# A change to a kernel

A Trainium2 kernel in Tile. Each change is traced through the code before it is run; then its result is given, and at the end why.

## The inputs

From the reference program:

~~~python
kernel_name = 'mk_sandwich_d1_jaxref_r8_37dac5'
~~~

The reference program's inputs, by name, type and shape:

~~~text
L0_attn_x: float32 [2, 1024, 128]
L0_attn_gamma_in: float32 [128]
L0_attn_Wq: float32 [128, 1024]
L0_attn_Wk: float32 [128, 1024]
L0_attn_Wv: float32 [128, 1024]
L0_attn_gnn_w: float32 [2, 64, 64]
L0_attn_gnn_b: float32 [2, 64]
L0_attn_lin_w: float32 [64, 64]
L0_attn_lin_b: float32 [64]
L0_attn_Wo: float32 [1024, 128]
L0_attn_gamma_out: float32 [128]
L0_ffn_wqkv: float32 [2, 128, 1536]
L0_ffn_q_scale: float32 [2, 64]
L0_ffn_k_scale: float32 [2, 64]
L0_ffn_wo: float32 [2, 512, 128]
L0_ffn_ln_g: float32 [2, 128]
L0_ffn_ln_b: float32 [2, 128]
L0_ffn_w1: float32 [2, 128, 682]
L0_ffn_b1: float32 [2, 682]
L0_ffn_w2: float32 [2, 341, 128]
L0_ffn_b2: float32 [2, 128]
~~~

## The kernel

This version passes the check below. Parts that the changes do not touch are left out, as marked.

~~~python
from contextlib import ExitStack
import concourse.bass as bass
import concourse.tile as tile
from concourse import mybir
from concourse.masks import make_identity
# ... lines 6 to 11 stand in the diff
PSUM = bass.MemoryType.PSUM
P = 128
B, N, DIM = 2, 1024, 128
NB = N // P
H1, D = 16, 64
NPAIR = H1 // 2
DEPTH, H2 = 2, 8
INNER = H2 * D
HID = 341
WINDOW = 64
CH = 4
NC_ = NB // CH
TC = CH * P
EPS = 1e-5
NEG = -1e30
HCH = [(0, 128), (128, 128), (256, HID - 256)]
@with_exitstack
def sandwich(
    ctx: ExitStack,
# ... lines 31 to 55 left out
):
    nc = tc.nc
    V, S, G, T = nc.vector, nc.scalar, nc.gpsimd, nc.tensor
    const = ctx.enter_context(tc.tile_pool(name="const", bufs=1))
    small = ctx.enter_context(tc.tile_pool(name="small", bufs=3))
    psS = ctx.enter_context(tc.tile_pool(name="psS", bufs=2, space=PSUM))
    psT = ctx.enter_context(tc.tile_pool(name="psT", bufs=2, space=PSUM))
    psM = ctx.enter_context(tc.tile_pool(name="psM", bufs=2, space=PSUM))
    flip = [0]
    def evac(o, i):
        flip[0] ^= 1
        if flip[0]:
            S.copy(o, i)
        else:
            V.tensor_copy(o, i)
    def bank(pool, name, shape):
        return pool.tile(shape, F32, tag="b", name=name)
    def col(ap):
        return ap.rearrange("(p o) -> p o", o=1)
    def f32(ap):
# ... lines 76 to 83 stand in the diff
    xl = const.tile([P, N], F32R, name="xl")
    x1 = [
# ... lines 86 to 110 stand in the diff
        wp = c1.enter_context(tc.tile_pool(name="wp", bufs=1))
        p1 = c1.enter_context(tc.tile_pool(name="p1", bufs=1))
        p2 = c1.enter_context(tc.tile_pool(name="p2", bufs=2))
        wj = c1.enter_context(tc.tile_pool(name="wj", bufs=1))
        p3 = c1.enter_context(tc.tile_pool(name="p3", bufs=3))
        g_in = wp.tile([P, 1], F32, name="g_in")
        nc.sync.dma_start(g_in, col(gamma_in))
        def weights(name, src, c0, n, k, bufs):
            st = wj.tile([P, n], F32, name=name + "s", bufs=bufs)
            hi = wj.tile([P, n], F32R, name=name + "h", bufs=bufs)
            lo = wj.tile([P, n], F32R, name=name + "l", bufs=bufs)
            nc.sync.dma_start(st, src[:, c0 : c0 + n])
            S.activation(hi, st, AF.Copy, scale=k)
            V.scalar_tensor_tensor(lo, st, k, f32(hi), ALU.mult, ALU.subtract)
            return hi, lo
        def block_diag(name, src):
            t = wp.tile([P, P], F32, name=name)
            G.memset(t, 0.0)
            for e in range(2):
                nc.scalar.dma_start(t[e * D : (e + 1) * D, e * D : (e + 1) * D], src)
# ... lines 131 to 134 left out
        lb = wp.tile([P, 1], F32, name="lb")
# ... lines 136 to 140 left out
        g_out = wp.tile([P, DIM], F32, name="g_out")
        nc.scalar.dma_start(g_out, gamma_out.partition_broadcast(P))
        wo2 = wp.tile([P, NPAIR, DIM], F32, name="wo2_")
        y0 = wp.tile([P, 1], F32, name="y0")
        def out_weights():
            pt = bank(psT, "pt", [P, 4, P])
            T.transpose(pt[:, 0, :], lw, ident)
            lwT = wp.tile([P, P], F32, name="lwT")
            V.tensor_copy(lwT, pt[:, 0, :])
            for g in range(2):
                pw = bank(psM, "pm", [P, 4, P])
                T.matmul(
                    pw.rearrange("p a b -> p (a b)"),
                    lwT,
                    wo_sb[:, g * 4 : g * 4 + 4, :].rearrange("p a b -> p (a b)"),
                    start=True,
                    stop=True,
                )
                V.tensor_copy(wo2[:, g * 4 : g * 4 + 4, :], pw)
            pw = bank(psM, "pm", [P, 512])
            for h in range(NPAIR):
                T.matmul(
                    pw[:, 0:1], wo_sb[:, h, :], lb, start=h == 0, stop=h == NPAIR - 1
# ... lines 164 to 211 stand in the diff
            return 8 * jb + ib if jb < 4 else (7 - jb) * 9 + ib + 1
        count = [0]
        vcur = [None]
        def project(b, hp):
            r = Pair()
            r.b, r.hp = b, hp
            r.Q, r.K1, r.K2 = (
                [p3.tile([P, N], F32R, name=f"{nm_}{e}", tag=nm_) for e in range(2)]
                for nm_ in ("Q", "Kh", "Kl")
            )
            r.LT = [p2.tile([P, 36, P], F32, name=f"LT{e}") for e in range(2)]
            r.Z = p2.tile([P, NB, 2], F32, name="Z")
            r.A = p2.tile([P, NB, 2], F32, name="A")
            def qk(wi, c, hi, lo):
                own = [slice(e * D, (e + 1) * D) for e in range(2)]
                s = slice(c * 512, (c + 1) * 512)
                ps = bank(psM, "pm", [P, 512])
                T.matmul(ps, hi, xh[:, s], start=True, stop=False)
                T.matmul(ps, hi, xl[:, s], start=False, stop=False)
                T.matmul(ps, lo, xh[:, s], start=False, stop=True)
                for e in range(2):
                    o, t = own[e], own[1 - e]
                    if wi == 0:
                        S.copy(r.Q[e][o, s], ps[o, :])
                        V.tensor_tensor(
                            r.Q[e][t, s], ps[o, :], f32(r.Q[e][o, s]), ALU.subtract
                        )
                    else:
                        S.copy(r.K1[e][o, s], ps[o, :])
                        V.tensor_tensor(
                            r.K2[e][o, s], ps[o, :], f32(r.K1[e][o, s]), ALU.subtract
                        )
# ... lines 244 to 251 stand in the diff
                r.V = vcur[0][:, :, (hp % 2) * P : (hp % 2 + 1) * P]
                if hp % 2 == 0:
                    for g in range(NB // 2):
                        pv = bank(psM, "pm", [P, 2, 2 * P])
                        for i in range(2):
                            rows = slice((g * 2 + i) * P, (g * 2 + i + 1) * P)
                            o = pv[:, i, :]
                            T.matmul(o, xh[:, rows], hi, start=True, stop=False)
                            T.matmul(o, xh[:, rows], lo, start=False, stop=False)
                            T.matmul(o, xl[:, rows], hi, start=False, stop=True)
                        evac(vv[:, g * 2 : g * 2 + 2, :], pv)
                        yield
                else:
                    for g in range(NB // 2):
                        yield
                for c in range(2):
                    qk(1, c, *wk_)
                    yield
                    qk(0, c, *wq_)
                    yield
            return r, steps()
        def scores(r, e, ib):
            w = (ib + 1) * P
            ps = bank(psS, "ps_s", [P, 2, 512])
            for c in range((w + 511) // 512):
                n = min(512, w - c * 512)
                s = slice(c * 512, c * 512 + n)
                lhs = r.Q[e][:, ib * P : w]
                T.matmul(ps[:, c, :n], lhs, r.K2[e][:, s], start=True, stop=False)
                T.matmul(ps[:, c, :n], lhs, r.K1[e][:, s], start=False, stop=True)
            flat = ps.rearrange("p a b -> p (a b)")
            dg = flat[:, ib * P : w]
            V.tensor_tensor(dg, dg, masks_sb[:, 2, :], ALU.add)
            nm = small.tile([P, 1], F32, name="nm")
# ... lines 286 to 292 stand in the diff
        def flip_blocks(r, e, ib, ex):
            w = (ib + 1) * P
            junk = p1.tile([P, P], F32, name="junk")
            V.scalar_tensor_tensor(
                junk,
                ex[:, ib * P : w],
                1.0,
                ident,
                ALU.mult,
                ALU.mult,
                accum_out=r.A[:, ib, e : e + 1],
            )
            for j0 in range(0, ib + 1, 4):
# ... lines 306 to 309 left out
                pt = bank(psT, "pt", [P, 4, P])
                for i, j in enumerate(js):
                    T.transpose(pt[:, i, :], ex[:, j * P : (j + 1) * P], ident)
                p0 = pos(js[0], ib)
                st = 8 if j0 == 0 else 9
                evac(r.LT[e][:, p0 : p0 + st * (n - 1) + 1 : st, :], pt[:, :n, :])
        def spread(r, c, F, pv, j0, j1):
            for jb in range(j0, j1):
# ... lines 318 to 320 left out
                for e in range(2):
                    hd = slice(e * D, (e + 1) * D)
                    q0 = pos(jb, i0)
# ... lines 324 to 333 left out
        def graph(r, l, aggT, F, dst, c):
# ... lines 335 to 341 left out
            pg = bank(psM, "pm", [P, 4, P])
# ... lines 343 to 351 left out
        def self_loops(r, c):
            for e in range(2):
                p0, st = (0, 9) if c == 0 else (8, 8)
# ... lines 355 to 364 left out
        def layers(r, before):
# ... lines 366 to 369 left out
            V.reciprocal(r.rdeg, r.rdeg)
            r.oT = []
            r.f1 = p1.tile([P, NB, P], F32, name="f1")
            f0 = p1.tile([P, NB, P], F32, name="f0")
            def attended(c, pv):
                b4 = slice(4 * c, 4 * c + 4)
                oT = p3.tile([P, 512], F32, name="oT")
                r.oT.append(oT)
                evac(oT, pv)
                cv = p2.tile([P, 4, P], F32, name="cv", bufs=1)
                G.tensor_tensor(
                    eh(cv),
                    eh(r.V[:, b4]),
                    oma[:, b4].unsqueeze(3).to_broadcast([P, 4, 2, D]),
                    ALU.mult,
                )
                self_loops(r, c)
                pt = bank(psT, "pt", [P, 4, P])
                for i in range(4):
                    T.transpose(pt[:, i, :], cv[:, i, :], ident)
                aggT = p2.tile([P, 512], F32, name="aggT")
# ... lines 391 to 397 stand in the diff
            yield 0.45
            if before:
                b_graph, b_rest = before
                yield from b_graph()
            graph(r, 0, aggT, r.V, f0, 0)
            gelu(f0, 0)
            yield 0.48
            pv = bank(psM, "pm", [P, 512])
            yield from spread(r, 1, r.V, pv, 0, 3)
            if before:
                yield from b_rest()
            yield from spread(r, 1, r.V, pv, 3, 8)
            aggT = attended(1, pv)
            yield 0.45
            pv = bank(psM, "pm", [P, 512])
            yield from spread(r, 0, f0, pv, 0, 2)
            graph(r, 0, aggT, r.V, f0, 1)
            gelu(f0, 1)
            yield 0.48
            yield from spread(r, 0, f0, pv, 2, 4)
            aggT = p2.tile([P, 512], F32, name="aggT")
            evac(aggT, pv)
            pv = bank(psM, "pm", [P, 512])
            yield from spread(r, 1, f0, pv, 0, 2)
            graph(r, 1, aggT, f0, r.f1, 0)
            yield 0.48
            yield from spread(r, 1, f0, pv, 2, 8)
            aggT = p2.tile([P, 512], F32, name="aggT")
            evac(aggT, pv)
            def last_graph():
# ... lines 428 to 430 left out
                yield 0.48
            def rest():
                for c in range(2):
                    s = slice(c * 512, (c + 1) * 512)
                    pt = bank(psT, "pt", [P, 4, P])
                    for i in range(4):
                        T.transpose(pt[:, i, :], r.f1[:, 4 * c + i, :], ident)
                    fT = p2.tile([P, 512], F32, name="fT")
                    evac(fT, pt.rearrange("p a b -> p (a b)"))
                    yield 0.45
# ... lines 441 to 447 stand in the diff
                        V.tensor_tensor(y, py, y, ALU.add)
# ... lines 449 to 455 stand in the diff
        out_weights()
        order = [(b, hp) for b in range(B) for hp in range(NPAIR)]
        blk_order = [(e, ib) for e in range(2) for ib in (0, 7, 1, 6, 2, 5, 3, 4)]
        pend, last = None, None
        DELAY = 1
        for k, (b, hp) in enumerate(order):
            r = nxt
# ... lines 463 to 477 stand in the diff
                    while done < WORK * spent / 20.6:
                        w = next(pend, None)
                        if w is None:
                            break
                        done += w
            while waiting:
                flip_blocks(*waiting.pop(0))
            if todo:
                for _ in todo:
                    pass
            if pend:
                for _ in pend:
# ... lines 490 to 758 stand in the diff
    "L0_attn_gamma_out", "L0_ffn_wqkv", "L0_ffn_q_scale", "L0_ffn_k_scale", "L0_ffn_wo",
    "L0_ffn_ln_g", "L0_ffn_ln_b", "L0_ffn_w1", "L0_ffn_b1", "L0_ffn_w2", "L0_ffn_b2",
]
_OUTS = [((B, N, DIM), "float32")]
def _constants():
    import numpy as np
    f = np.float32
    i = np.arange(P)[:, None]
    j = np.arange(P)[None, :]
    q = i % WINDOW
    band = (j >= q) & (j <= q + WINDOW)
    first = band & ((i >= WINDOW) | (j >= WINDOW))
    masks = np.stack([np.where(ok, 0.0, NEG) for ok in (band, first, j <= i)], axis=1)
    half = np.arange(0, D, 2, dtype=f)
    inv = f(1.0) / f(10000.0) ** (half / f(D))
    t = np.arange(N, dtype=f)
    fr = (t[:, None] * inv[None, :]).astype(f).astype(np.float64)
    base = (half + f(0.4 * D)) / f(1.4 * D)
    power = (t - N // 2) / f(WINDOW // 2)
    scale = base[None, :].astype(np.float64) ** power[:, None].astype(np.float64)
# ... lines 779 to 781 left out
    rot = np.stack(
# ... lines 783 to 790 left out
    rot = rot.reshape(NB, P, 4, D).transpose(1, 0, 2, 3)
    return np.ascontiguousarray(masks, dtype=f), np.ascontiguousarray(rot, dtype=f)
def kernel(**inputs):
# ... lines 794 to 799 left out
    masks, rot = _constants()
    arrays, args = {}, []
    for name, a in [(n, inputs[n]) for n in _INS] + [("masks", masks), ("rot", rot)]:
        a = _np.ascontiguousarray(a)
        arrays[f"in_{name}_dram"] = a
        args.append(nc.dram_tensor(f"in_{name}_dram", a.shape, _mybir.dt.from_np(a.dtype), kind="ExternalInput").ap())
    for i, (shape, dtype) in enumerate(_OUTS):
        dt = _mybir.dt.from_np(_np.dtype(dtype))
        args.append(nc.dram_tensor(f"out_{i}_dram", shape, dt, kind="ExternalOutput").ap())
# ... lines 809 to 813 left out
~~~

## The check

Each version is built for the chip and then run in the instruction-level simulator with its race detector on. The run must end, and the outputs must be finite and agree with the reference within bounds. A version can fail by a data race, a semaphore race, a deadlock, NaN or inf, wrong values, a read of memory that it has not written, or a refusal by the build. The simulator fills memory that was never written with NaN and refuses most reads of bytes that still belong to an earlier tile. Tile gives a tile its slot at its first write; tiles of one tag take their slots in the order in which the code first writes them, while other ready work may be reordered; a deadlock over slots is found when the kernel is built.

## Change 1, to the kernel above

~~~diff
--- before.py
+++ after.py
@@ -6,6 +6,7 @@
 from concourse._compat import with_exitstack
 F32 = mybir.dt.float32
 F32R = mybir.dt.float32r
+I32 = mybir.dt.int32
 AF = mybir.ActivationFunctionType
 ALU = mybir.AluOpType
 AX = mybir.AxisListType
@@ -76,8 +77,6 @@
         return ap.bitcast(F32)
     ident = const.tile([P, P], F32, name="ident")
     make_identity(nc, ident)
-    eps = const.tile([P, 1], F32, name="eps")
-    V.memset(eps, EPS)
     masks_sb = const.tile([P, 3, P], F32, name="masks_sb")
     nc.sync.dma_start(masks_sb, masks)
     xh = const.tile([P, N], F32R, name="xh")
@@ -86,25 +85,48 @@
         const.tile([P, NB, DIM], F32, name="x1"),
         f32(xh).rearrange("p (t c) -> p t c", t=NB),
     ]
-    yT = [const.tile([P, N], F32, name=f"y{b}") for b in range(B)]
-    xc = [[yT[b][:, c * TC : (c + 1) * TC] for c in range(NC_)] for b in range(B)]
-    def ln_stats(srcs):
+    X = [const.tile([P, NC_, TC + 2], F32, name=f"X{b}") for b in range(B)]
+    lower, upper = slice(0, D), slice(D, P)
+    last_table = [None]
+    def act(*a, **k):
+        i = S.activation(*a, **k).ins
+        if last_table[0] is not None:
+            tc.add_manual_dep(
+                i,
+                last_table[0].name,
+                mybir.DependencyInfo(
+                    mybir.DependencyClass.NoSync, mybir.DependencyReason.DATA
+                ),
+                reason="table order",
+            )
+        last_table[0] = i
+    def rsqrt(y, x, tmp):
+        V.tensor_scalar(tmp.bitcast(I32), x.bitcast(I32), 1, None, ALU.logical_shift_right)
+        V.tensor_scalar(
+            y.bitcast(I32), tmp.bitcast(I32), -1.0, float(0x5F3759DF), ALU.mult, ALU.add
+        )
+        for _ in range(3):
+            V.tensor_tensor(tmp, y, y, ALU.mult)
+            V.scalar_tensor_tensor(tmp, tmp, -0.5, x, ALU.mult, ALU.mult)
+            V.scalar_tensor_tensor(y, tmp, 1.5, y, ALU.add, ALU.mult)
+    def ln_stats(srcs, twice=False):
         n = len(srcs)
         st = small.tile([P, NB, 6], F32, name="st")
         mv = small.tile([P, NB, 2], F32, name="mv")
         for i, s in enumerate(srcs):
             V.bn_stats(st[:, i, :], s)
             V.bn_aggr(mv[:, i, :], st[:, i, :])
-        rs = small.tile([P, NB], F32, name="rs")
-        S.activation(rs[:, :n], mv[:, :n, 1], AF.Sqrt, bias=eps)
-        V.reciprocal(rs[:, :n], rs[:, :n])
-        return mv, rs
-    def ln(dsts, srcs):
-        mv, rs = ln_stats(srcs)
+        va = small.tile([P, 3, NB], F32, name="va")
+        k, e = (1.0 + EPS, EPS * EPS) if twice else (1.0, EPS)
+        V.tensor_scalar(va[:, 0, :n], mv[:, :n, 1], k, e, ALU.mult, ALU.add)
+        rsqrt(va[:, 1, :n], va[:, 0, :n], va[:, 2, :n])
+        return mv, va[:, 1]
+    def scaled(dst, src, mv, rs, i):
+        V.tensor_scalar(dst, src, mv[:, i, 0:1], rs[:, i : i + 1], ALU.subtract, ALU.mult)
+    def ln(dsts, srcs, twice=False):
+        mv, rs = ln_stats(srcs, twice)
         for i, (d, s) in enumerate(zip(dsts, srcs)):
-            V.tensor_scalar(
-                d, s, mv[:, i, 0:1], rs[:, i : i + 1], ALU.subtract, ALU.mult
-            )
+            scaled(d, s, mv, rs, i)
     def blocks(t):
         return [t[:, i, :] for i in range(t.shape[1])]
     with ExitStack() as c1:
@@ -164,48 +186,58 @@
                 )
             V.tensor_copy(y0, pw[:, 0:1])
         def head(b):
-            t = p3.tile([P, NB, DIM], F32, name="lnx", tag="ex")
-            for i in range(2):
-                s = slice(i * 4, i * 4 + 4)
+            for g in range(NB // 4):
+                t = p3.tile([P, NB, DIM], F32, name="lnx", tag="ex")[:, :4, :]
                 nc.sync.dma_start(
-                    t[:, s, :], x[b, i * 512 : i * 512 + 512].rearrange("(t p) c -> p t c", p=P)
-                )
-            ln(blocks(t), blocks(t))
-            ln(blocks(t), blocks(t))
-            for g in range(NB // 4):
+                    t, x[b, g * 512 : g * 512 + 512].rearrange("(t p) c -> p t c", p=P)
+                )
+                mv, rs = ln_stats(blocks(t), twice=True)
+                yield
+                for i in range(4):
+                    scaled(t[:, i, :], t[:, i, :], mv, rs, i)
                 s = slice(g * 512, (g + 1) * 512)
                 pt = bank(psT, "pt", [P, 4, P])
                 for i in range(4):
-                    T.transpose(pt[:, i, :], t[:, g * 4 + i, :], ident)
+                    T.transpose(pt[:, i, :], t[:, i, :], ident)
                 flat = pt.rearrange("p a b -> p (a b)")
                 S.activation(xh[:, s], flat, AF.Copy, scale=g_in)
                 V.scalar_tensor_tensor(
                     xl[:, s], flat, g_in, f32(xh[:, s]), ALU.mult, ALU.subtract
                 )
+                yield
         def tail(b):
-            y = p3.tile([P, NB, DIM], F32, name="yb", tag="ex")
             for g in range(NB // 4):
+                y = p3.tile([P, NB, DIM], F32, name="yb", tag="ex")
+                t, y = y[:, 4:, :], y[:, :4, :]
+                rows = slice(g * 512, g * 512 + 512)
+                nc.sync.dma_start(t, x[b, rows].rearrange("(t p) c -> p t c", p=P))
                 pt = bank(psT, "pt", [P, 4, P])
                 for i in range(4):
-                    r = slice((g * 4 + i) * P, (g * 4 + i + 1) * P)
-                    T.transpose(pt[:, i, :], yT[b][:, r], ident)
-                S.copy(y[:, g * 4 : g * 4 + 4, :], pt)
-            ln(blocks(y), blocks(y))
-            G.tensor_tensor(
-                y, y, g_out.unsqueeze(1).to_broadcast([P, NB, DIM]), ALU.mult
-            )
-            ln(blocks(y), blocks(y))
-            t = p3.tile([P, NB, DIM], F32, name="xb", tag="ex")
-            nc.sync.dma_start(t, x[b].rearrange("(t p) c -> p t c", p=P))
-            G.tensor_tensor(y, t, y, ALU.add)
-            nc.sync.dma_start(x1[b], y)
-            t = p3.tile([P, NB, DIM], F32, name="lnx1", tag="ex")
-            ln(blocks(t), blocks(y))
-            for c in range(NC_):
+                    T.transpose(pt[:, i, :], X[b][:, g, i * P : (i + 1) * P], ident)
+                mv, rs = ln_stats(blocks(pt))
+                for i in range(4):
+                    scaled(y[:, i, :], pt[:, i, :], mv, rs, i)
+                yield
+                G.tensor_tensor(
+                    y, y, g_out.unsqueeze(1).to_broadcast([P, 4, DIM]), ALU.mult
+                )
+                ln(blocks(y), blocks(y))
+                yield
+                G.tensor_tensor(y, t, y, ALU.add)
+                nc.sync.dma_start(x1[b][:, g * 4 : g * 4 + 4, :], y)
+                ln(blocks(t), blocks(y))
+                yield
                 pt = bank(psT, "pt", [P, CH, P])
                 for i in range(CH):
-                    T.transpose(pt[:, i, :], t[:, c * CH + i, :], ident)
-                evac(xc[b][c], pt.rearrange("p a b -> p (a b)"))
+                    T.transpose(pt[:, i, :], t[:, i, :], ident)
+                flat = pt.rearrange("p a b -> p (a b)")
+                S.copy(X[b][lower, g, 0:TC], flat[lower, :])
+                V.tensor_copy(X[b][upper, g, 1 : TC + 1], flat[upper, :])
+                if g == 0:
+                    G.memset(X[b][upper, 0, 0:1], 0.0)
+                else:
+                    V.tensor_copy(X[b][upper, g, 0:1], X[b][upper, g - 1, TC : TC + 1])
+                yield
         class Pair:
             pass
         def pos(jb, ib):
@@ -244,8 +276,8 @@
                         nc.sync.dma_start(f32(r.K1[e][t, s]), f32(r.K1[e][o, s]))
                         nc.sync.dma_start(f32(r.K2[e][t, s]), f32(r.K2[e][o, s]))
             def steps():
-                wq_ = weights("q", Wq, hp * P, P, D**-0.5, 2)
-                wk_ = weights("k", Wk, hp * P, P, 1.0, 2)
+                wq_ = weights("q", Wq, hp * P, P, D**-0.5, 1)
+                wk_ = weights("k", Wk, hp * P, P, 1.0, 1)
                 if hp % 2 == 0:
                     hi, lo = weights("v", Wv, hp * P, 2 * P, 1.0, 1)
                     vv = vcur[0] = p2.tile([P, NB, 2 * P], F32, name="vv")
@@ -286,7 +318,7 @@
             V.tensor_reduce(nm, flat[:, :w], AX.X, ALU.max, negate=True)
             ex = p3.tile([P, N], F32, name="ex", tag="ex")
             z = r.Z[:, ib, e : e + 1]
-            S.activation(ex[:, :w], flat[:, :w], AF.Exp, bias=nm, accum_out=z)
+            act(ex[:, :w], flat[:, :w], AF.Exp, bias=nm, accum_out=z)
             V.reciprocal(z, z)
             G.tensor_scalar(ex[:, :w], ex[:, :w], z, 1.0, ALU.mult, ALU.mult)
             return ex
@@ -391,7 +423,7 @@
                 V.tensor_tensor(aggT, pt.rearrange("p a b -> p (a b)"), oT, ALU.add)
                 return aggT
             def gelu(t, c):
-                S.activation(t[:, 4 * c : 4 * c + 4], t[:, 4 * c : 4 * c + 4], AF.Gelu)
+                act(t[:, 4 * c : 4 * c + 4], t[:, 4 * c : 4 * c + 4], AF.Gelu)
             pv = bank(psM, "pm", [P, 512])
             yield from spread(r, 0, r.V, pv, 0, 4)
             aggT = attended(0, pv)
@@ -441,7 +473,7 @@
                     py = bank(psM, "pm", [P, 512])
                     T.matmul(py, wo_sb[:, r.hp, :], r.oT[c], start=True, stop=False)
                     T.matmul(py, wo2[:, r.hp, :], fT, start=False, stop=True)
-                    y = yT[r.b][:, s]
+                    y = X[r.b][:, c, 0:TC]
                     if r.hp == 0:
                         S.activation(y, py, AF.Identity, bias=y0)
                     else:
@@ -449,7 +481,8 @@
                     yield 1.7
             r.left = (last_graph, rest)
         WORK = 15.4 + 0.9 + 2 + 4.3
-        head(0)
+        for _ in head(0):
+            pass
         nxt, todo = project(0, 0)
         for _ in todo:
             pass
@@ -463,15 +496,20 @@
             done = spent = 0.0
             waiting = []
             todo = None
+            side = None
             if k + 1 < len(order):
-                if hp == NPAIR - 1 and b + 1 < B:
-                    head(b + 1)
                 nxt, todo = project(*order[k + 1])
+                if hp == NPAIR - 1:
+                    side = head(b + 1)
+            if b == 1 and hp == 2:
+                side = tail(0)
             for i, (e, ib) in enumerate(blk_order):
                 waiting.append((r, e, ib, scores(r, e, ib)))
                 if len(waiting) > DELAY:
                     flip_blocks(*waiting.pop(0))
-                if todo and (i in (1, 3, 5, 7) or i in (9, 11, 13, 15)):
+                if side and i % 2 == 0:
+                    next(side, None)
+                if todo and i % 2 and (i > 8 or hp < NPAIR - 1):
                     next(todo, None)
                 spent += 0.3 + 0.22 * (ib + 1)
                 if pend:
@@ -490,269 +528,327 @@
                     pass
             pend = layers(r, last.left if last else None)
             last = r
-            if b == 1 and hp == 1:
-                tail(0)
         for _ in pend:
             pass
         for g in last.left:
             for _ in g():
                 pass
-        tail(1)
+        for _ in tail(1):
+            pass
     wp = ctx.enter_context(tc.tile_pool(name="wp2", bufs=1))
     p1 = ctx.enter_context(tc.tile_pool(name="q1", bufs=1))
     p2 = ctx.enter_context(tc.tile_pool(name="q2", bufs=2))
-    wqkv_sb = [wp.tile([P, 3 * INNER], F32, name=f"wqkv{l}") for l in range(DEPTH)]
-    for l in range(DEPTH):
-        nc.sync.dma_start(wqkv_sb[l], wqkv[l])
-    wo2_sb, w1_sb, w2_sb, lg_sb, lb_sb, b1_sb, b2_sb = ([] for _ in range(7))
-    rot_sb = wp.tile([P, NB, 4, D], F32, name="rot_sb")
-    nc.scalar.dma_start(rot_sb, rot)
-    qs_sb = []
-    for l in range(DEPTH):
-        t = wp.tile([P, 2, D], F32, name=f"qs{l}")
-        nc.scalar.dma_start(t[:, 0, :], q_scale[l].partition_broadcast(P))
-        nc.scalar.dma_start(t[:, 1, :], k_scale[l].partition_broadcast(P))
-        qs_sb.append(t)
-        t = wp.tile([P, INNER // P, DIM], F32, name=f"wo{l}")
-        nc.sync.dma_start(t, wo[l].rearrange("(h p) c -> p h c", p=P))
-        wo2_sb.append(t)
-        t = wp.tile([P, 2 * HID], F32, name=f"w1{l}")
-        nc.sync.dma_start(t, w1[l])
-        w1_sb.append(t)
-        t = wp.tile([P, 3, DIM], F32, name=f"w2{l}")
-        for c, (o, m) in enumerate(HCH):
-            nc.sync.dma_start(t[:m, c, :], w2[l, o : o + m, :])
-        w2_sb.append(t)
-        t = wp.tile([P, 6], F32, name=f"b1{l}")
+    p5 = ctx.enter_context(tc.tile_pool(name="q5", bufs=5))
+    class Layer:
+        pass
+    def load_layer(l):
+        w = Layer()
+        st = p1.tile([P, 3 * INNER], F32, name="wst", tag="m")
+        nc.sync.dma_start(st, wqkv[l])
+        w.tab = p1.tile([P, NB, 2, 2, D], F32, name="tab")
+        nc.scalar.dma_start(w.tab.rearrange("p t a w d -> p t (a w) d"), rot)
+        w.qkv = [wp.tile([P, 3 * INNER], F32R, name=f"wqkv{i}{l}") for i in range(2)]
+        for c in range(3):
+            s = slice(c * INNER, (c + 1) * INNER)
+            S.copy(w.qkv[0][:, s], st[:, s])
+            V.tensor_tensor(w.qkv[1][:, s], st[:, s], f32(w.qkv[0][:, s]), ALU.subtract)
+        qs = p1.tile([P, 2, D], F32, name="qs")
+        nc.scalar.dma_start(qs[:, 0, :], q_scale[l].partition_broadcast(P))
+        nc.scalar.dma_start(qs[:, 1, :], k_scale[l].partition_broadcast(P))
+        h = D // 2
+        for a, o, n in ((0, 0, D), (1, h, h)):
+            for p in range(0, D, n):
+                t = w.tab[:, :, a, :, p : p + n]
+                sc = qs[:, :, (p + o) % D : (p + o) % D + n]
+                G.tensor_tensor(t, t, sc.unsqueeze(1).to_broadcast([P, NB, 2, n]), ALU.mult)
+        w.wo = wp.tile([P, INNER // P, DIM], F32, name=f"wo{l}")
+        nc.sync.dma_start(w.wo, wo[l].rearrange("(h p) c -> p h c", p=P))
+        st1 = p1.tile([P, 2, 3, P], F32, name="w1st", tag="m")
+        G.memset(st1[:, :, 2, HID - 2 * P :], 0.0)
+        nc.sync.dma_start(
+            st1.rearrange("p a b c -> p a (b c)")[:, :, 0:HID],
+            w1[l].rearrange("p (a c) -> p a c", a=2),
+        )
+        lg = small.tile([P, 1], F32, name="lg")
+        lb = small.tile([P, 1], F32, name="lb")
+        nc.scalar.dma_start(lg, col(ln_g[l]))
+        nc.scalar.dma_start(lb, col(ln_b[l]))
+        w.w1 = [wp.tile([P, 2, 3, P], F32R, name=f"w1{i}{l}") for i in range(2)]
+        S.activation(w.w1[0], st1, AF.Copy, scale=lg)
+        V.scalar_tensor_tensor(w.w1[1], st1, lg, f32(w.w1[0]), ALU.mult, ALU.subtract)
+        w.b1 = wp.tile([P, 2, 3], F32, name=f"b1{l}")
+        G.memset(w.b1, 0.0)
         for g in range(2):
             for c, (o, m) in enumerate(HCH):
                 nc.scalar.dma_start(
-                    t[:m, g * 3 + c : g * 3 + c + 1],
-                    col(b1[l, g * HID + o : g * HID + o + m]),
-                )
-        b1_sb.append(t)
-        for lst, src, nm_ in ((lg_sb, ln_g, "lg"), (lb_sb, ln_b, "lb"), (b2_sb, b2, "b2")):
-            t = wp.tile([P, 1], F32, name=f"{nm_}{l}")
-            nc.scalar.dma_start(t, col(src[l]))
-            lst.append(t)
-    def rot_tables(l):
-        t = p1.tile([P, NB, 2, 2, D], F32, name="tab")
-        r4 = rot_sb.rearrange("p t (a w) d -> p t a w d", a=2)
-        qs = qs_sb[l].unsqueeze(1)
-        h = D // 2
-        G.tensor_tensor(
-            t[:, :, 0], r4[:, :, 0], qs.to_broadcast([P, NB, 2, D]), ALU.mult
-        )
-        for a, o in ((0, h), (h, 0)):
-            G.tensor_tensor(
-                t[:, :, 1, :, a : a + h],
-                r4[:, :, 1, :, a : a + h],
-                qs[:, :, :, o : o + h].to_broadcast([P, NB, 2, h]),
+                    w.b1[:m, g, c : c + 1], col(b1[l, g * HID + o : g * HID + o + m])
+                )
+        pb = bank(psM, "pm", [P, 512])
+        for g in range(2):
+            for c in range(3):
+                i = g * 3 + c
+                T.matmul(pb[:, i : i + 1], st1[:, g, c, :], lb, start=True, stop=True)
+        bf = w.b1.rearrange("p a b -> p (a b)")
+        V.tensor_tensor(bf, pb[:, 0:6], bf, ALU.add)
+        w.w2 = wp.tile([P, 3, DIM], F32, name=f"w2{l}")
+        G.memset(w.w2[:, 2, :], 0.0)
+        for c, (o, m) in enumerate(HCH):
+            nc.sync.dma_start(w.w2[:m, c, :], w2[l, o : o + m, :])
+        w.b2 = wp.tile([P, 1], F32, name=f"b2{l}")
+        nc.scalar.dma_start(w.b2, col(b2[l]))
+        return w
+    class Job:
+        pass
+    hd2 = D // 2
+    def begin_a(j):
+        j.hh = p2.tile([P, TC], F32R, name="hh")
+        j.hl = p2.tile([P, TC], F32R, name="hl")
+        S.copy(j.hh, j.X[:, 0:TC])
+        V.tensor_tensor(j.hl, j.X[:, 0:TC], f32(j.hh), ALU.subtract)
+        j.KT = p2.tile([P, 4, WINDOW + TC], F32, name="KT")
+        j.v, j.vo, j.QT, j.raw, j.ss = [], [], [], [], []
+    def project2(j, t):
+        w, c = j.w, j.c
+        cols = slice(t * P, (t + 1) * P)
+        ps = bank(psS, "ps_qk", [P, 2, 512])
+        pv = bank(psM, "pm", [P, INNER])
+        for i, o in enumerate((ps[:, 0, :], ps[:, 1, :], pv)):
+            s = slice(i * INNER, (i + 1) * INNER)
+            T.matmul(o, j.hh[:, cols], w.qkv[0][:, s], start=True, stop=False)
+            T.matmul(o, j.hh[:, cols], w.qkv[1][:, s], start=False, stop=False)
+            T.matmul(o, j.hl[:, cols], w.qkv[0][:, s], start=False, stop=True)
+        raw = p5.tile([P, 2, H2, D], F32, name="raw", bufs=4)
+        j.raw.append(raw)
+        flat = ps.rearrange("p a b -> p (a b)")
+        S.copy(raw.rearrange("p w h d -> p (w h d)"), flat)
+        sq = p2.tile([P, 2 * H2, D], F32, name="sq", tag="t4")
+        S.activation(sq.rearrange("p h d -> p (h d)"), flat, AF.Square)
+        if t % 2 == 0:
+            j.ss.append(small.tile([P, 3, 2, 2 * H2], F32, name="ss", bufs=4))
+        ss = j.ss[t // 2]
+        V.tensor_reduce(ss[:, 0, t % 2], sq, AX.X, ALU.add)
+        v = p5.tile([P, INNER], F32, name="v", bufs=6)
+        vo = p5.tile([P, INNER], F32, name="vo", bufs=6)
+        evac(v, pv)
+        if t == 0 and c == 0:
+            G.memset(vo[:D, :], 0.0)
+        else:
+            before = j.v[-1] if t else j.prev.v[-1]
+            nc.sync.dma_start(vo[:D, :], before[D:P, :])
+        nc.sync.dma_start(vo[D:P, :], v[:D, :])
+        j.v.append(v)
+        j.vo.append(vo)
+        tb = c * CH + t
+        qb = p2.tile([P, 2, H2, D], F32, name="qb", tag="t4")
+        for a, o in ((0, hd2), (hd2, 0)):
+            V.tensor_tensor(
+                qb[:, :, :, a : a + hd2],
+                raw[:, :, :, o : o + hd2],
+                w.tab[:, tb, 1, :, a : a + hd2].unsqueeze(2).to_broadcast([P, 2, H2, hd2]),
                 ALU.mult,
             )
-        return t
-    def shifted(name, cur, prev):
-        t = p2.tile([P, TC], F32, name=name)
-        u = slice(D, P)
-        G.tensor_copy(t[:D, :], cur[:D, :])
-        G.tensor_copy(t[u, 1:TC], cur[u, 0 : TC - 1])
-        if prev is None:
-            G.memset(t[u, 0:1], 0.0)
-        else:
-            G.tensor_copy(t[u, 0:1], prev[u, TC - 1 : TC])
-        return t
-    def chunk(l, b, c, tab, st):
-        cur, prev = xc[b][c], xc[b][c - 1] if c else None
-        hA = shifted("hA", cur, prev)
-        w = wqkv_sb[l]
-        raw = p1.tile([P, CH, 2 * H2, D], F32, name="raw")
-        v = p2.tile([P, CH, INNER], F32, name="v")
-        vo = p1.tile([P, CH, INNER], F32, name="vo")
-        ss = small.tile([P, CH, 2 * H2], F32, name="ss")
-        if c == 0:
-            G.memset(vo[:D, 0, :], 0.0)
-        else:
-            nc.sync.dma_start(vo[:D, 0, :], st["v"][D:P, CH - 1, :])
-        for t in range(CH):
-            lhs = hA[:, t * P : (t + 1) * P]
-            ps = bank(psS, "ps_qk", [P, 2, 512])
-            for i in range(2):
-                T.matmul(
-                    ps[:, i, :], lhs, w[:, i * INNER : (i + 1) * INNER], start=True, stop=True
-                )
-            pv = bank(psM, "pm", [P, INNER])
-            T.matmul(pv, lhs, w[:, 2 * INNER :], start=True, stop=True)
-            S.copy(
-                raw[:, t].rearrange("p h d -> p (h d)"), ps.rearrange("p a b -> p (a b)")
+        G.tensor_tensor(
+            raw, raw, w.tab[:, tb, 0].unsqueeze(2).to_broadcast([P, 2, H2, D]), ALU.mult
+        )
+        G.tensor_tensor(raw, raw, qb, ALU.add)
+        if t % 2:
+            x, y, tmp = (ss[:, i].rearrange("p t h -> p (t h)") for i in range(3))
+            V.tensor_scalar_max(x, x, 1e-24)
+            rsqrt(y, x, tmp)
+    def rn(j, t, i):
+        return j.ss[t // 2][:, 1, t % 2, i * H2 : (i + 1) * H2]
+    def turn(j, t):
+        raw = j.raw[t]
+        G.tensor_tensor(
+            raw[:, 1], raw[:, 1], rn(j, t, 1).unsqueeze(2).to_broadcast([P, H2, D]), ALU.mult
+        )
+        QT = p5.tile([P, 4, P], F32, name="QT", bufs=3)
+        j.QT.append(QT)
+        if t == 0 and j.c == 0:
+            G.memset(j.KT[:, :, 0:WINDOW], 0.0)
+        elif t == 0:
+            G.tensor_copy(j.KT[:, :, 0:WINDOW], j.prev.KT[:, :, TC : TC + WINDOW])
+        k0 = WINDOW + t * P
+        for i, dst in ((0, QT), (1, j.KT[:, :, k0 : k0 + P])):
+            pt = bank(psT, "pt", [P, 4, P])
+            for hp in range(4):
+                T.transpose(
+                    pt[:, hp, :],
+                    raw[:, i, 2 * hp : 2 * hp + 2, :].rearrange("p h d -> p (h d)"),
+                    ident,
+                )
+            evac(dst, pt)
+    def attend(j, t):
+        mask = masks_sb[:, 1 if j.c == 0 and t == 0 else 0, :]
+        ps = bank(psS, "ps_l", [P, 2, 4, P])
+        for hp in range(4):
+            for e in range(2):
+                rows = slice(e * D, (e + 1) * D)
+                for wn in range(2):
+                    q0 = wn * WINDOW
+                    k0 = t * P + q0
+                    T.matmul(
+                        ps[wn * D : (wn + 1) * D, e, hp, :],
+                        j.QT[t][rows, hp, q0 : q0 + WINDOW],
+                        j.KT[rows, hp, k0 : k0 + 2 * WINDOW],
+                        start=True,
+                        stop=True,
+                    )
+        sm = p2.tile([P, 8, P], F32, name="sm")
+        V.tensor_tensor(
+            sm,
+            ps.rearrange("p e h k -> p (e h) k"),
+            mask.unsqueeze(1).to_broadcast([P, 8, P]),
+            ALU.add,
+        )
+        rq = small.tile([P, 2, 4], F32, name="rq8")
+        V.tensor_copy(rq, rn(j, t, 0).rearrange("p (h e) -> p e h", e=2))
+        rq = rq.rearrange("p e h -> p (e h)")
+        nm = small.tile([P, 8], F32, name="nm8")
+        V.tensor_reduce(nm, sm, AX.X, ALU.max, negate=True)
+        V.tensor_tensor(nm, nm, rq, ALU.mult)
+        z = small.tile([P, 8], F32, name="z8")
+        for i in range(8):
+            act(
+                sm[:, i, :],
+                sm[:, i, :],
+                AF.Exp,
+                bias=nm[:, i : i + 1],
+                scale=rq[:, i : i + 1],
+                accum_out=z[:, i : i + 1],
             )
-            evac(v[:, t, :], pv)
-            nc.sync.dma_start(vo[D:P, t, :], v[:D, t, :])
-            if t + 1 < CH:
-                nc.sync.dma_start(vo[:D, t + 1, :], v[D:P, t, :])
-            sq = p2.tile([P, 2 * H2, D], F32, name="sq", tag="t4")
-            G.tensor_tensor(sq, raw[:, t], raw[:, t], ALU.mult)
-            V.tensor_reduce(ss[:, t, :], sq, AX.X, ALU.add)
-        ssf = ss.rearrange("p t h -> p (t h)")
-        V.tensor_scalar_max(ssf, ssf, 1e-24)
-        S.activation(ssf, ssf, AF.Sqrt)
-        V.reciprocal(ssf, ssf)
-        QT = p1.tile([P, 4, TC], F32, name="QT2")
-        KT = p2.tile([P, 4, WINDOW + TC], F32, name="KT2")
-        if c == 0:
-            G.memset(KT[:, :, 0:WINDOW], 0.0)
-        else:
-            G.tensor_copy(KT[:, :, 0:WINDOW], st["KT"][:, :, TC : TC + WINDOW])
-        h = D // 2
-        for t in range(CH):
-            tb = c * CH + t
-            n = raw[:, t]
-            V.tensor_tensor(
-                n, n, ss[:, t, :].unsqueeze(2).to_broadcast([P, 2 * H2, D]), ALU.mult
-            )
-            n4 = n.rearrange("p (w h) d -> p w h d", w=2)
-            qa = p2.tile([P, 2, H2, D], F32, name="qa", tag="t4")
-            qb = p1.tile([P, 2, H2, D], F32, name="qb")
-            G.tensor_tensor(
-                qa, n4, tab[:, tb, 0].unsqueeze(2).to_broadcast([P, 2, H2, D]), ALU.mult
-            )
-            for a, o in ((0, h), (h, 0)):
-                V.tensor_tensor(
-                    qb[:, :, :, a : a + h],
-                    n4[:, :, :, o : o + h],
-                    tab[:, tb, 1, :, a : a + h]
-                    .unsqueeze(2)
-                    .to_broadcast([P, 2, H2, h]),
-                    ALU.mult,
-                )
-            V.tensor_tensor(qa, qa, qb, ALU.add)
-            for i, dst in ((0, QT[:, :, t * P : (t + 1) * P]),
-                           (1, KT[:, :, WINDOW + t * P : WINDOW + (t + 1) * P])):
-                pt = bank(psT, "pt", [P, 4, P])
-                for hp in range(4):
-                    T.transpose(
-                        pt[:, hp, :],
-                        qa[:, i, 2 * hp : 2 * hp + 2, :].rearrange("p h d -> p (h d)"),
-                        ident,
-                    )
-                evac(dst, pt)
-        OT = p1.tile([P, 4, TC], F32, name="OT")
-        for t in range(CH):
-            mask = masks_sb[:, 1 if c == 0 and t == 0 else 0, :]
-            ps = bank(psS, "ps_l", [P, 2, 4, P])
-            for hp in range(4):
-                for e in range(2):
-                    rows = slice(e * D, (e + 1) * D)
-                    for wn in range(2):
-                        q0 = t * P + wn * WINDOW
-                        T.matmul(
-                            ps[wn * D : (wn + 1) * D, e, hp, :],
-                            QT[rows, hp, q0 : q0 + WINDOW],
-                            KT[rows, hp, q0 : q0 + 2 * WINDOW],
-                            start=True,
-                            stop=True,
-                        )
-            sm = p2.tile([P, 8, P], F32, name="sm")
-            V.tensor_tensor(
-                sm,
-                ps.rearrange("p e h k -> p (e h) k"),
-                mask.unsqueeze(1).to_broadcast([P, 8, P]),
-                ALU.add,
-            )
-            nm = small.tile([P, 8], F32, name="nm8")
-            V.tensor_reduce(nm, sm, AX.X, ALU.max, negate=True)
-            z = small.tile([P, 8], F32, name="z8")
-            for i in range(8):
-                S.activation(
-                    sm[:, i, :],
-                    sm[:, i, :],
-                    AF.Exp,
-                    bias=nm[:, i : i + 1],
-                    accum_out=z[:, i : i + 1],
-                )
-            V.reciprocal(z, z)
-            G.tensor_tensor(
-                sm, sm, z.unsqueeze(2).to_broadcast([P, 8, P]), ALU.mult
-            )
-            pT = p2.tile([P, 8, P], F32, name="pT")
-            for g in range(2):
-                pt = bank(psT, "pt", [P, 4, P])
-                for i in range(4):
-                    T.transpose(pt[:, i, :], sm[:, g * 4 + i, :], ident)
-                evac(pT[:, g * 4 : g * 4 + 4, :], pt)
-            po = bank(psM, "pm", [P, 4, P])
-            for hp in range(4):
+        V.reciprocal(z, z)
+        G.tensor_tensor(sm, sm, z.unsqueeze(2).to_broadcast([P, 8, P]), ALU.mult)
+        return sm
+    def attended2(j, t, sm):
+        if t == 0:
+            j.OT = p1.tile([P, 4, TC], F32, name="OT")
+        pT = []
+        for g in range(2):
+            pt = bank(psT, "pt", [P, 4, P])
+            for i in range(4):
+                T.transpose(pt[:, i, :], sm[:, g * 4 + i, :], ident)
+            pT.append(p2.tile([P, 4, P], F32, name="pT", bufs=3))
+            evac(pT[g], pt)
+        po = bank(psM, "pm", [P, 4, P])
+        for hp in range(4):
+            for wn in range(2):
+                q = slice(wn * WINDOW, (wn + 1) * WINDOW)
                 for e in range(2):
                     hd = slice((2 * hp + e) * D, (2 * hp + e + 1) * D)
-                    for wn in range(2):
-                        q = slice(wn * WINDOW, (wn + 1) * WINDOW)
-                        T.matmul(
-                            po[e * D : (e + 1) * D, hp, q],
-                            (v if wn else vo)[:, t, hd],
-                            pT[:, e * 4 + hp, q],
-                            start=True,
-                            stop=True,
-                        )
-            evac(OT[:, :, t * P : (t + 1) * P], po)
+                    T.matmul(
+                        po[e * D : (e + 1) * D, hp, q],
+                        (j.v if wn else j.vo)[t][:, hd],
+                        pT[e][:, hp, q],
+                        start=True,
+                        stop=True,
+                    )
+        evac(j.OT[:, :, t * P : (t + 1) * P], po)
+    def stage_c(j):
+        w = j.w
         px = bank(psM, "pm", [P, TC])
         for hp in range(4):
-            T.matmul(px, wo2_sb[l][:, hp, :], OT[:, hp, :], start=hp == 0, stop=hp == 3)
-        xa = p2.tile([P, TC], F32, name="xa", bufs=3)
-        V.tensor_tensor(xa, px, cur, ALU.add)
-        hB = shifted("hB", xa, st["xa"] if c else None)
+            T.matmul(px, w.wo[:, hp, :], j.OT[:, hp, :], start=hp == 0, stop=hp == 3)
+        halves = ((lower, slice(0, TC)), (upper, slice(1, TC + 1)))
+        xa = j.xa = p2.tile([P, TC + 2], F32, name="xa")
+        for rows, s in halves:
+            V.tensor_tensor(xa[rows, s], px[rows, :], j.X[rows, s], ALU.add)
+        def first(t, prev):
+            if prev is None:
+                G.memset(t[upper, 0:1], 0.0)
+            else:
+                V.tensor_copy(t[upper, 0:1], prev[upper, TC : TC + 1])
+        first(xa, j.prev.xa if j.c else None)
         pt = bank(psT, "pt", [P, CH, P])
         for i in range(CH):
-            T.transpose(pt[:, i, :], hB[:, i * P : (i + 1) * P], ident)
-        hn = p1.tile([P, CH, P], F32, name="hn", tag="hn")
+            T.transpose(pt[:, i, :], xa[:, i * P : (i + 1) * P], ident)
+        hn = p1.tile([P, CH, P], F32, name="hn")
         ln(blocks(hn), [pt[:, i, :] for i in range(CH)])
+        yield
         pt = bank(psT, "pt", [P, CH, P])
         for i in range(CH):
             T.transpose(pt[:, i, :], hn[:, i, :], ident)
-        hT = p2.tile([P, TC], F32, name="hT")
-        S.activation(
-            hT,
-            pt.rearrange("p a b -> p (a b)"),
-            AF.Identity,
-            bias=lb_sb[l],
-            scale=lg_sb[l],
-        )
+        hT = [p1.tile([P, TC], F32R, name=f"hT{i}") for i in range(2)]
+        flat = pt.rearrange("p a b -> p (a b)")
+        S.copy(hT[0], flat)
+        V.tensor_tensor(hT[1], flat, f32(hT[0]), ALU.subtract)
+        yield
         m = p1.tile([P, 3, TC], F32, name="m")
-        for i, (o, k) in enumerate(HCH):
+        for i in range(3):
             pa = bank(psM, "pm", [P, TC])
             pg = bank(psM, "pm", [P, TC])
-            T.matmul(pg[:k, :], w1_sb[l][:, HID + o : HID + o + k], hT, start=True, stop=True)
-            T.matmul(pa[:k, :], w1_sb[l][:, o : o + k], hT, start=True, stop=True)
-            ge = p2.tile([P, TC], F32, name="ge")
-            S.activation(ge[:k, :], pg[:k, :], AF.Gelu, bias=b1_sb[l][:k, 3 + i : 4 + i])
+            for g, o in ((1, pg), (0, pa)):
+                T.matmul(o, w.w1[0][:, g, i, :], hT[0], start=True, stop=False)
+                T.matmul(o, w.w1[0][:, g, i, :], hT[1], start=False, stop=False)
+                T.matmul(o, w.w1[1][:, g, i, :], hT[0], start=False, stop=True)
+            ge = p2.tile([P, TC], F32, name="ge", bufs=1)
+            act(ge, pg, AF.Gelu, bias=w.b1[:, 1, i : i + 1])
             V.scalar_tensor_tensor(
-                m[:k, i, :], pa[:k, :], b1_sb[l][:k, i : i + 1], ge[:k, :], ALU.add, ALU.mult
+                m[:, i, :], pa, w.b1[:, 0, i : i + 1], ge, ALU.add, ALU.mult
             )
+        yield
         px = bank(psM, "pm", [P, TC])
-        for i, (o, k) in enumerate(HCH):
-            T.matmul(px, w2_sb[l][:k, i, :], m[:k, i, :], start=i == 0, stop=i == 2)
-        nx = p2.tile([P, TC], F32, name="nx", bufs=5)
-        V.scalar_tensor_tensor(nx, px, b2_sb[l], xa, ALU.add, ALU.add)
-        st.update(v=v, KT=KT, xa=xa)
-        return nx
-    def finish(b, c, src):
-        pt = bank(psT, "pt", [P, CH, P])
-        for i in range(CH):
-            T.transpose(pt[:, i, :], src[:, i * P : (i + 1) * P], ident)
-        o = p1.tile([P, CH, P], F32, name="o", tag="hn")
-        ln(blocks(o), [pt[:, i, :] for i in range(CH)])
-        G.tensor_tensor(o, o, x1[b][:, c * CH : (c + 1) * CH, :], ALU.add)
-        nc.sync.dma_start(
-            out[b, c * TC : (c + 1) * TC, :].rearrange("(t p) d -> p t d", p=P), o
-        )
+        for i in range(3):
+            T.matmul(px, w.w2[:, i, :], m[:, i, :], start=i == 0, stop=i == 2)
+        if j.l < DEPTH - 1:
+            nx = j.nx = p5.tile([P, TC + 2], F32, name="nx")
+            for rows, s in halves:
+                V.scalar_tensor_tensor(
+                    nx[rows, s], px[rows, :], w.b2[rows, :], xa[rows, s], ALU.add, ALU.add
+                )
+            first(nx, j.prev.nx if j.c else None)
+        else:
+            nx = p5.tile([P, TC], F32, name="nx")
+            for rows, s in halves:
+                V.scalar_tensor_tensor(
+                    nx[rows, :], px[rows, :], w.b2[rows, :], xa[rows, s], ALU.add, ALU.add
+                )
+            pt = bank(psT, "pt", [P, CH, P])
+            for i in range(CH):
+                T.transpose(pt[:, i, :], nx[:, i * P : (i + 1) * P], ident)
+            o = p1.tile([P, CH, P], F32, name="o", tag="hn")
+            ln(blocks(o), [pt[:, i, :] for i in range(CH)])
+            G.tensor_tensor(o, o, x1[j.b][:, j.c * CH : (j.c + 1) * CH, :], ALU.add)
+            nc.sync.dma_start(
+                out[j.b, j.c * TC : (j.c + 1) * TC, :].rearrange("(t p) d -> p t d", p=P), o
+            )
+        yield
+    jobs = []
     for l in range(DEPTH):
-        tab = rot_tables(l)
-        new = [[None] * NC_ for _ in range(B)]
         for b in range(B):
-            st = {}
             for c in range(NC_):
-                new[b][c] = chunk(l, b, c, tab, st)
-                if l == DEPTH - 1:
-                    finish(b, c, new[b][c])
-        xc = new
+                j = Job()
+                j.l, j.b, j.c = l, b, c
+                j.prev = jobs[-1] if c else None
+                jobs.append(j)
+    tiles = [(j, t) for j in jobs for t in range(CH)]
+    n = len(tiles)
+    soft = {}
+    ends = {}
+    def at(s):
+        return tiles[s] if 0 <= s < n else None
+    for s in range(n + 12):
+        if s >= 8 and (s - 8) // CH < len(jobs):
+            i = (s - 8) // CH
+            if s % CH == 0:
+                ends[i] = stage_c(jobs[i])
+            next(ends[i])
+        if at(s - 4):
+            attended2(*at(s - 4), soft.pop(s - 4))
+        if at(s - 3):
+            soft[s - 3] = attend(*at(s - 3))
+        if at(s - 2):
+            turn(*at(s - 2))
+        if at(s):
+            j, t = at(s)
+            if t == 0:
+                k = jobs.index(j)
+                if j.b == 0 and j.c == 0:
+                    w = load_layer(j.l)
+                j.w = w
+                j.X = X[j.b][:, j.c, :] if j.l == 0 else jobs[k - B * NC_].nx
+                begin_a(j)
+            project2(j, t)
 _INS = [
     "L0_attn_x", "L0_attn_gamma_in", "L0_attn_Wq", "L0_attn_Wk", "L0_attn_Wv",
     "L0_attn_gnn_w", "L0_attn_gnn_b", "L0_attn_lin_w", "L0_attn_lin_b", "L0_attn_Wo",
~~~

### Trace

1. Hunks in order.
- `I32` is added.
- The const tile `eps` goes. `X[b]` is [P,2,514] fp32 in place of `yT`.
- `act` chains table activations. `rsqrt` replaces Sqrt plus reciprocal. `ln_stats` gains `twice`.
- `head` and `tail` become generators working 4 blocks at a time on tag "ex".
- `wj` q/k weights go from bufs 2 to 1. Exp and Gelu go through `act`.
- The pair loop drives `side`.
- Phase two is rewritten as a software pipeline (`load_layer`, `project2`, `turn`, `attend`, `attended2`, `stage_c`) with pools wp2, q1, q2, q5.

2. `rsqrt`. The shift writes `tmp`, and the second op writes `y` as int32 from `tmp * -1 + 0x5F3759DF`. The Trainium skill states that VectorE computes in fp32, exact only below 2^24, so the seed loses low bits. That costs a relative seed error near 1e-5, well under the seed's own error of a few percent, and three Newton steps of `y(1.5 - 0.5xy²)` remove both. With `twice`, the product of two LNs is 1/sqrt(v(1+e)+e²), which matches `(1.0 + EPS, EPS * EPS)`. In `project2`, `x` is at least 1e-24, so `y` stays below about 1e12, which is finite.

3. `head` and `tail` yields. `head` has 2 groups × 2 yields = 4; `tail` has 2 × 4 = 8. `if side and i % 2 == 0` gives 8 calls (i = 0..14), and no code follows the last yield, so both complete. Does project(1,0) read `xh` too early? At hp = 7, todo starts at i = 9, while head(1) finishes at i = 6. The b = 0 projections were drained in the previous pair. Is `X[0]` complete for tail(0)? The `left` parts of (0,7) run inside layers of (1,0), drained during (1,1), and the tail starts in (1,2).

4. Tag "ex", three slots. The tail tile lives from i = 0 to i = 6 (transposes of `t` are in its fourth segment). Could blocks starve? `scores(i)` takes one slot while block i-1 holds another; `flip_blocks` then frees i-1 before scores(i+1). That is two plus the tail's one: 3 of 3, each release earlier in the code than the next first write. The second tail tile comes at i = 8, after the first is done. `head` behaves likewise, holding its tile over one yield. Bufs 1 for q/k is also free of a cycle, since pair k's steps end before pair k+1's begin.

5. `X` layout. Pair sums use columns 0:512 on all partitions. `tail` transposes them, then writes lower 0:512, upper 1:513 and upper column 0 (a memset or the previous chunk's column 512). Later reads use `[:, 0:TC]` or those halves; columns 512/513 of lower and 513 of upper are never read. `xa` and the layer-0 `nx` repeat this with `first`. Last-layer `nx` is [P,512], filled unshifted.

6. `load_layer`. `st1`: columns 85..127 of chunk 2 are memset, and the DMA fills 341 of 384, so all 384 are written. `w.b1` and chunk 2 of `w.w2` are zeroed before partial DMAs; padded hidden rows give (0+0)·gelu(0) = 0. Six matmuls with `start=True` share bank `pb`: the Trainium skill says `first_mm` clears bits, not data, and none accumulates, so all six columns survive. Folding `lb` through unscaled `st1` matches W1ᵀ(lg·hn + lb). Table halves: a = 1, p = 0 takes scales 32:64, and p = 32 takes 0:32, as the removed code did.

7. Pipeline timing, tile s = 0. project2 at 0, turn at 2, attend at 3, attended2 at 4. `turn(0)` needs `rn`, which `project2` writes at t = 1 (step 1). Middle: tile 17 is job 4, t = 1; its rsqrt is at step 17 and turn at 19. Last: tile 31 has attended2 at 35. stage_c of job 7 takes steps 36..39, four `next` calls for four yields; at s = 40 the index is 8, not below 8.

8. Slots in that pipeline.
- `raw` lives three steps, of 4; `v`/`vo` about four, of 6; `QT` one, of 3; `ss` three pairs, of 4.
- `OT` of job k is read at 4k+8 in stage_c, which stands before attended2 of job k+1.
- `nx` of job k is last read at 4k+24; jobs k+1..k+3 are written by 4k+23 and k+4 at 4k+27, so four are live of 5.
- `KT` of job k is last read at 4k+6, and job k+2 writes at 4k+10.
- Tag "m": `wst` at s = 16 follows job 1's `m` (last read 15) and precedes job 2's (18). `tab` is last read at step 15, then rewritten at 16.

No new first write stands before the reads it waits for.

9. Attention arithmetic. Keys are normalised in `turn`; the query norm enters as `scale=rq` and `nm * rq`. rq > 0, so the maximum stays the maximum and masked entries go to exp of a huge negative, 0. `rq` order `(h e) -> e h` matches `sm` index e·4+h, and `pT[e][:, hp]` matches too. `vo` holds the preceding half and the first half, agreeing with KT's 64 offset.

10. PSUM. psS 2 × 2 banks, psT 2, psM 2: 8 banks. In `attend`, row tiles e = 0 and 1 write separate banks, meeting the skill's row-tile rule. In `tail`, S and V both read `flat`; the banks are under Tile's tracking. GpSimd operands are all SBUF.

11. SBUF in phase two, padded to 32 bytes. const: 512 + 1536 + 3·4096 + 2·4128 = 22592. small (visible): 576 + 192 + 288 + 96 + 1536 + 5·96 = 3168. wp2: 2·(12288 + 2048 + 6144 + 1536 + 64) = 44160. q1: 6144 + 8192 + 512 + 8192 + 2048 + 4096 = 29184. q2: 8192 + 18432 + 8192 + 8192 + 6144 + 4160 + 2048 = 55360. q5: 16384 + 24576 + 6144 + 10400 = 57504. Sum 211968, against about 208 KiB (about 212,800): about 800 bytes left. Left-out lines might add tiles to `small`; the printed total fits. Phase one shrinks: six 512-byte tiles leave `wj`, and `small` grows less than that.

12. `act` edges. Each new activation names the preceding one, so with the later instruction as the dependent all edges follow code order and agree with the slot order; NoSync suffices on one engine. The alternative reading of the argument order would make a cycle, but the names are used as an instruction that stores its predecessor's name.

13. No fault follows from the printed lines. The riskiest accesses are the shifted columns of `X`/`xa`, closed by `first(...)` and the `X[b][upper, g, 0:1]` writes; what remains is the thin space margin and the edge direction. The forecast is a pass.

Verdict before the run: it passes the check (chance of passing: 77 in 100).

### Result

The version passed the check.

## Why change 1 passed

A near version read memory that it had not written, or went out of bounds:

~~~text
RuntimeError: Attempt to read data for sbuf tensor KT_9854 (id: 1440) accessed memory that's potentially conflicting with
  - LT1_8360 (line 254, id: 1242)
~~~

From that version to this one:

~~~diff
--- before.py
+++ after.py
@@ -607,8 +607,4 @@
         V.tensor_tensor(j.hl, j.X[:, 0:TC], f32(j.hh), ALU.subtract)
         j.KT = p2.tile([P, 4, WINDOW + TC], F32, name="KT")
-        if j.c == 0:
-            G.memset(j.KT[:, :, 0:WINDOW], 0.0)
-        else:
-            G.tensor_copy(j.KT[:, :, 0:WINDOW], j.prev.KT[:, :, TC : TC + WINDOW])
         j.v, j.vo, j.QT, j.raw, j.ss = [], [], [], [], []
     def project2(j, t):
@@ -669,4 +665,8 @@
         QT = p5.tile([P, 4, P], F32, name="QT", bufs=3)
         j.QT.append(QT)
+        if t == 0 and j.c == 0:
+            G.memset(j.KT[:, :, 0:WINDOW], 0.0)
+        elif t == 0:
+            G.tensor_copy(j.KT[:, :, 0:WINDOW], j.prev.KT[:, :, TC : TC + WINDOW])
         k0 = WINDOW + t * P
         for i, dst in ((0, QT), (1, j.KT[:, :, k0 : k0 + P])):
~~~

The easiest place to break was the 64-column prefix of `KT` that a chunk takes from its predecessor: `G.tensor_copy(j.KT[:, :, 0:WINDOW], j.prev.KT[:, :, TC : TC + WINDOW])`.

Columns 512 to 575 of the earlier chunk's `KT` are filled by its `turn` at `t` = 3, with `k0` = 64 + 384 = 448. In the pipeline `turn` runs two steps after `project2`. Job 0's tile 3 is turned at step 5, while `begin_a` of job 1 runs at step 4.

The near version made the copy in `begin_a`, one step before those columns had a writer. Its message reports a read of a `KT` tile over bytes potentially conflicting with `LT1`, a tile of the earlier phase. This is likely job 1's copy reading job 0's `KT`; the message does not name the reading instruction.

Here the copy stands in `turn` under `elif t == 0:`. For job 1 that is step 6, after step 5, so Tile sees the write first and orders the copy behind it. The memset branch moved along with it.

The deciding rule comes from the checker: it refuses most reads of bytes that still belong to an earlier tile, so here the copy must stand behind the write of those columns in program order. The step numbers come from the code.

On a chip. No chip run of this version is shown, and a pass in the simulator leaves that open.

The trace in hindsight. Steps 7 and 8 came closest to deciding it. Step 7 sets `turn` two steps late, and step 8 gives `KT` slot lifetimes: last read at 4k+6, rewritten at 4k+10, both correct. Neither asks whether `j.prev.KT[:, :, TC : TC + WINDOW]` is written before it is copied: `turn` of tile 4k+3 at 4k+5, the copy at 4k+6. Step 13 chose the shifted columns instead, so the real risk was left unclosed.

Step 11's total of 211968 bytes stands.

Step 11 allowed for left-out lines, and step 12 guessed the edge direction. The pass settles that the build found space and no deadlock.

To carry over. When a loop is turned into a software pipeline, compare for each value carried between chunks the step that writes it with the step that reads it; a carry whose step comes before its producer's reads bytes not yet written.
